# A change to a kernel

A Trainium2 kernel in Tile for eight cores. Each change is traced through the code before it is run; then its result is given, and at the end why.

## The inputs

From the reference program:

~~~python
kernel_name = 'mk_seq_postln_d1_jaxref_r8_ee2948'
_drawn_inputs = setup_float32
def setup_float32(seed: int=0):
    np.random.seed(seed)
    _w = jnp.asarray
    def _L0_attn_setup():
        import jax, jax.numpy as jnp
        import numpy as np
        D_MODEL = 128
        N_HEADS = 16
        SEQ_LEN = 256
        BATCH = 4
        D_HEAD = D_MODEL // N_HEADS
        key = jax.random.key(0)
        ks = jax.random.split(key, 5)
        s = 1.0 / np.sqrt(D_MODEL)
        x = jax.random.normal(ks[0], (BATCH, SEQ_LEN, D_MODEL), dtype=jnp.float32)
        W_qkv = jax.random.uniform(ks[1], (3 * D_MODEL, D_MODEL), jnp.float32, -s, s)
        b_qkv = jax.random.uniform(ks[2], (3 * D_MODEL,), jnp.float32, -s, s)
        W_o = jax.random.uniform(ks[3], (D_MODEL, D_MODEL), jnp.float32, -s, s)
        b_o = jax.random.uniform(ks[4], (D_MODEL,), jnp.float32, -s, s)
        return {'x': x, 'W_qkv': W_qkv, 'b_qkv': b_qkv, 'W_o': W_o, 'b_o': b_o}
    _L0_attn_in = _L0_attn_setup()
    def _L0_ffn_setup():
        import jax, jax.numpy as jnp
        import numpy as np
        B, T, D = (2, 256, 128)
        DCD = 512
        RET = 128
        NEXP = 512
        NKEYS = 64
        H = 4
        KPH = 8
        key = jax.random.key(0)
        ks = jax.random.split(key, 10)
        s = lambda k, shape, scale: jax.random.normal(k, shape, jnp.float32) * scale
        return {'hidden_states': jax.random.normal(ks[0], (B, T, D), jnp.float32), 'Wg': s(ks[1], (D, DCD), 0.02), 'bg': jnp.zeros((DCD,), jnp.float32), 'Wu': s(ks[2], (D, DCD), 0.02), 'bu': jnp.zeros((DCD,), jnp.float32), 'Wd': s(ks[3], (DCD, D), 0.02), 'bd': jnp.zeros((D,), jnp.float32), 'Wq': s(ks[4], (D, RET * H), 0.02), 'keys': s(ks[5], (H, NKEYS, 2, RET // 2), 0.02), 'down_embed': s(ks[6], (NEXP, D), 0.02), 'up_embed': s(ks[7], (NEXP, D), 0.02)}
    _L0_ffn_in = _L0_ffn_setup()
    _d = {'L0_attn_x': _L0_attn_in['x'], 'L0_attn_W_qkv': _L0_attn_in['W_qkv'], 'L0_attn_b_qkv': _L0_attn_in['b_qkv'], 'L0_attn_W_o': _L0_attn_in['W_o'], 'L0_attn_b_o': _L0_attn_in['b_o'], 'L0_ffn_Wg': _L0_ffn_in['Wg'], 'L0_ffn_bg': _L0_ffn_in['bg'], 'L0_ffn_Wu': _L0_ffn_in['Wu'], 'L0_ffn_bu': _L0_ffn_in['bu'], 'L0_ffn_Wd': _L0_ffn_in['Wd'], 'L0_ffn_bd': _L0_ffn_in['bd'], 'L0_ffn_Wq': _L0_ffn_in['Wq'], 'L0_ffn_keys': _L0_ffn_in['keys'], 'L0_ffn_down_embed': _L0_ffn_in['down_embed'], 'L0_ffn_up_embed': _L0_ffn_in['up_embed']}
    _x0 = _d['L0_attn_x']
    _d['L0_attn_x'] = jax.random.normal(jax.random.fold_in(jax.random.key(0), 1), (4, 1024, 128), dtype=_x0.dtype)
    del _x0
    return _d
def setup_float32(seed=0):
    import zlib
    import numpy as np
    out = dict(_drawn_inputs(seed))
    spreads = {'L0_ffn_bg': (0.0, 0.8), 'L0_ffn_bu': (0.0, 0.8), 'L0_ffn_bd': (0.0, 0.1)}
    factors = {'L0_ffn_Wg': 4.416,
     'L0_ffn_Wu': 4.35,
     'L0_ffn_Wd': 3.949,
     'L0_ffn_Wq': 8.0,
     'L0_ffn_keys': 8.0,
     'L0_ffn_down_embed': 7.049,
     'L0_ffn_up_embed': 7.42}
    for name, (base, spread) in spreads.items():
        noise = np.random.default_rng([zlib.crc32(name.encode()), seed]).standard_normal(out[name].shape)
        drawn = base * np.exp(spread * noise) if base else spread * noise
        out[name] = jnp.asarray(drawn.astype(out[name].dtype))
    for name, factor in factors.items():
        out[name] = (out[name] * factor).astype(out[name].dtype)
    return out
def setup_inputs():
    return {k: jnp.asarray(v).astype(jnp.bfloat16) for k, v in setup_float32(0).items()}
~~~

## The kernel

This version passes the check below.

~~~python
import contextlib
import ml_dtypes
import numpy as np
from concourse import bass, mybir
from concourse.masks import make_identity
from concourse.replica_groups import get_cc_xor_peer_info
ACT = mybir.ActivationFunctionType
ALU = mybir.AluOpType
AX = mybir.AxisListType
ENG = mybir.EngineType
BF = mybir.dt.bfloat16
F32 = mybir.dt.float32
I32 = mybir.dt.int32
NEG = -1.0e30
EPS = 1e-5
SAFE = 50.0
AHEAD = 300
RT8 = float(1.0 / np.sqrt(8.0))
def input_shard_spec():
    return {"L0_attn_x": (("core_a", "core_b"), None, None)}
def kernel(tc, ins, outs):
    nc = tc.nc
    x = ins["L0_attn_x"]
    out = outs[0]
    bf = ml_dtypes.bfloat16
    k_ = np.arange(128)[:, None]
    i_ = np.arange(64)[None, :]
    cmask = np.stack([np.where(k_ <= 2 * i_ + hf, 0.0, NEG) for hf in (0, 1)]).astype(bf)
    cmask_d = nc.inline_tensor(cmask, name="cmask_c")
    kidx_d = nc.inline_tensor(np.arange(1024, dtype=np.float32)[None, :], name="kidx_c")
    p_ = np.arange(128)[:, None]
    fc = np.concatenate(
        [
            ((p_ % 32) // 8 == np.arange(4)[None, :]),
            (p_ // 8 == np.arange(16)[None, :]),
            (p_ // 32 == np.arange(4)[None, :]),
            np.stack([2 * p_ + hf + 256 * np.arange(4)[None, :] for hf in (0, 1)], axis=2).reshape(128, 8),
        ],
        axis=1,
    ).astype(np.float32)
    fc_d = nc.inline_tensor(fc, name="fc_c")
    with (
        tc.sbuf_pool(name="const", bufs=1) as cp,
        tc.sbuf_pool(name="work", bufs=2) as wp,
        tc.sbuf_pool(name="pp", bufs=6) as pp,
        tc.psum_pool(name="ps_s", bufs=2) as ps_s,
        tc.psum_pool(name="ps_o", bufs=1) as ps_o,
        tc.psum_pool(name="ps_f", bufs=1) as ps_f,
        tc.psum_pool(name="ps_m", bufs=2) as ps_m,
    ):
        half_pool = nc.gpsimd.partition_id() & 1
        half_dve = nc.vector.partition_id() & 1
        def mm(shape, dt=F32, front=False):
            if front:
                t = ps_f.tile([128, 512], F32, name="mf", tag="mf")
            else:
                t = ps_m.tile([128, 512], F32, name="mm", tag="mm")
            v = t[:] if dt == F32 else t[:].bitcast(dt)
            return v[: shape[0], : shape[1]]
        ident = cp.tile([128, 128], BF, name="ident")
        wqkv = cp.tile([128, 3, 128], BF, name="wqkv")
        xn = cp.tile([128, 4, 2, 128], BF, name="xn")
        cm = cp.tile([128, 64], BF, name="cm")
        cms = cp.tile([128, 2, 64], BF, name="cms")
        kidx = cp.tile([128, 1024], F32, name="kidx")
        fct = cp.tile([128, 32], F32, name="fct")
        bqkv = cp.tile([128, 3], BF, name="bqkv")
        rows = cp.tile([128, 1280], BF, name="rows")
        va = cp.tile([128, 8, 16, 9], BF, name="va")
        pz = [cp.tile([128, 16, 128], BF, name=f"pz{t}") for t in range(2)]
        kTg = cp.tile([128, 4, 1024], BF, name="kTg")
        ones = cp.tile([128, 128], BF, name="ones")
        mhalf = cp.tile([128, 1], F32, name="mhalf")
        warm = cp.tile([128, 1], F32, name="warm")
        epst = cp.tile([128, 1], F32, name="epst")
        xr = x[0].rearrange("(c p two) d -> p c two d", two=2, p=128)
        nc.sync.dma_start(out=xn[:, 0:1], in_=xr[:, 0:1])
        nc.scalar.dma_start(out=wqkv[:], in_=ins["L0_attn_W_qkv"][:, :].rearrange("(a p) d -> p a d", p=128))
        nc.scalar.dma_start(out=cms[:], in_=cmask_d[:, :, :].rearrange("o p d -> p o d"))
        nc.sync.dma_start(out=xn[:, 1:4], in_=xr[:, 1:4])
        with nc.allow_non_contiguous_dma(reason="bias columns"):
            nc.gpsimd.dma_start(out=bqkv[:], in_=ins["L0_attn_b_qkv"][:].rearrange("(a p) -> p a", p=128))
        nc.gpsimd.dma_start(out=fct[:], in_=fc_d[:, :])
        make_identity(nc, ident[:])
        jm = fct[:, 0:4]
        hm = fct[:, 4:20]
        gm = fct[:, 20:24]
        last_key = fct[:, 24:32].rearrange("p (t two) -> p t two", two=2)
        wqm = cp.tile([128, 576], BF, name="wqm")
        wkm = cp.tile([128, 640], BF, name="wkm")
        zero = cp.tile([128, 512], BF, name="zero")
        nc.vector.memset(zero[:].bitcast(F32), 0.0)
        nc.vector.memset(mhalf[:], -0.5)
        nc.gpsimd.memset(epst[:], EPS)
        nc.scalar.activation(warm[:], mhalf[:], ACT.Exp)
        nc.vector.memset(wqm[:].bitcast(F32), 0.0)
        nc.vector.memset(wkm[:].bitcast(F32), 0.0)
        nc.vector.memset(rows[:].bitcast(F32), 0.0)
        nc.vector.memset(pz[0][:, :, 0:64], 0.0)
        bqf = cp.tile([128, 3], F32, name="bqf")
        bqm = cp.tile([128, 4], F32, name="bqm")
        bkm = cp.tile([128, 4], F32, name="bkm")
        nc.gpsimd.tensor_copy(bqf[:], bqkv[:])
        nc.gpsimd.tensor_copy(cm[:], cms[:, bass.ds(half_pool, 1), :].rearrange("p o d -> p (o d)"))
        nc.gpsimd.tensor_tensor(bqm[:], jm, bqf[:, 0:1].to_broadcast([128, 4]), op=ALU.mult)
        nc.gpsimd.tensor_tensor(bkm[:], gm, bqf[:, 1:2].to_broadcast([128, 4]), op=ALU.mult)
        nc.gpsimd.memset(va[:, :, :, 8], 1.0)
        nc.gpsimd.memset(ones[:], 1.0)
        nc.gpsimd.memset(kTg[:, :, 512:1024], 0.0)
        nc.gpsimd.memset(pz[1][:, :, 0:64], 0.0)
        def keep_busy(n, rhs=None, d=None, n_cols=512):
            if d is None:
                d = ps_s.tile([128, 2, 512], F32, name="s", tag="s")
            for i in range(n):
                nc.tensor.matmul(
                    d[:, i % 2, 0:n_cols], lhsT=zero[:, 0:128], rhs=zero[:] if rhs is None else rhs, start=True, stop=True
                )
        wo = cp.tile([128, 128], BF, name="wo")
        nc.sync.dma_start(out=wo[:], in_=ins["L0_attn_W_o"][:, :])
        wq = cp.tile([128, 4, 2, 64], BF, name="wq")
        for p in range(2):
            nc.sync.dma_start(
                out=wq[:, :, p, :], in_=ins["L0_ffn_Wq"][:, p * 256 : (p + 1) * 256].rearrange("d (h n) -> d h n", h=4)
            )
        keys = cp.tile([128, 2, 128], BF, name="keys")
        nc.sync.dma_start(
            out=keys[:],
            in_=ins["L0_ffn_keys"][:, :, :, :].rearrange("h k p n -> (h k) (p n)").rearrange("(a q) n -> q a n", q=128),
        )
        de = cp.tile([128, 4, 128], BF, name="de")
        nc.sync.dma_start(out=de[:], in_=ins["L0_ffn_down_embed"][:, :].rearrange("(c p) d -> p c d", p=128))
        nc.sync.dma_start(out=rows[0:1, 1152:1280], in_=ins["L0_attn_b_o"][None, :])
        wg = cp.tile([128, 512], BF, name="wg")
        nc.sync.dma_start(out=wg[:], in_=ins["L0_ffn_Wg"][:, :])
        nc.sync.dma_start(out=rows[0:1, 0:512], in_=ins["L0_ffn_bg"][None, :])
        wu = cp.tile([128, 512], BF, name="wu")
        nc.sync.dma_start(out=wu[:], in_=ins["L0_ffn_Wu"][:, :])
        nc.sync.dma_start(out=rows[0:1, 512:1024], in_=ins["L0_ffn_bu"][None, :])
        wd = cp.tile([128, 4, 128], BF, name="wd")
        nc.sync.dma_start(out=wd[:], in_=ins["L0_ffn_Wd"][:, :].rearrange("(c p) d -> p c d", p=128))
        ue = cp.tile([128, 4, 128], BF, name="ue")
        nc.sync.dma_start(out=ue[:], in_=ins["L0_ffn_up_embed"][:, :].rearrange("(c p) d -> p c d", p=128))
        nc.sync.dma_start(out=rows[0:1, 1024:1152], in_=ins["L0_ffn_bd"][None, :])
        nc.sync.dma_start(out=kidx[:], in_=kidx_d[:, :].to_broadcast([128, 1024]))
        wT = cp.tile([128, 256], BF, name="wT")
        xT = cp.tile([128, 1024], BF, name="xT")
        xTq = cp.tile([128, 512], BF, name="xTq")
        kT = cp.tile([128, 1024], BF, name="kT")
        qm = cp.tile([128, 4, 512], BF, name="qm")
        xq = cp.tile([128, 4, 128], BF, name="xq")
        def transpose_x(c):
            px = mm([128, 256], BF, c == 0)
            for e in range(2):
                nc.tensor.transpose(px[:, e * 128 : (e + 1) * 128], xn[:, c, e, :], ident[:])
            nc.vector.tensor_copy(xTq[:, c * 128 : (c + 1) * 128], px[:, bass.ds(half_dve * 128, 128)])
            nc.scalar.copy(
                xT[:, c * 256 : (c + 1) * 256].rearrange("d (p e) -> d p e", e=2),
                px.rearrange("d (e p) -> d p e", e=2),
            )
        def project_k(c):
            cs = slice(c * 256, (c + 1) * 256)
            pk = mm([128, 256])
            nc.tensor.matmul(pk, lhsT=wT[:, 0:128], rhs=xT[:, cs], start=True, stop=True)
            nc.scalar.activation(kT[:, cs], pk, ACT.Identity, bias=bqf[:, 1:2])
        def spread_k(c):
            cs = slice(c * 256, (c + 1) * 256)
            for g in range(4):
                ps = slice(32 * g, 32 * g + 32)
                nc.sync.dma_start(out=kTg[ps, g, cs], in_=kT[ps, cs])
        def project_spread_k(c):
            cs = slice(c * 256, (c + 1) * 256)
            for b in range(2):
                pk = mm([128, 512]).rearrange("p (g k) -> p g k", g=2)
                for i in range(2):
                    g = 2 * b + i
                    nc.tensor.matmul(
                        pk[:, i, :], lhsT=wkm[:, g * 128 : (g + 1) * 128], rhs=xT[:, cs], start=True, stop=True
                    )
                if c == 0 and b == 0:
                    for g in range(2):
                        nc.scalar.activation(kTg[:, g, cs], pk[:, g, :], ACT.Identity, bias=bkm[:, g : g + 1])
                else:
                    nc.vector.tensor_tensor(
                        kTg[:, 2 * b : 2 * b + 2, cs],
                        pk,
                        bkm[:, 2 * b : 2 * b + 2, None].to_broadcast([128, 2, 256]),
                        op=ALU.add,
                    )
        def gather_k():
            for g in range(4):
                ps = slice(32 * g, 32 * g + 32)
                nc.sync.dma_start(out=kT[ps, 0:512], in_=kTg[ps, g, 0:512])
        def project_q(c):
            pq = mm([128, 512])
            for j in range(4):
                nc.tensor.matmul(
                    pq[:, j * 128 : (j + 1) * 128],
                    lhsT=wqm[:, j * 136 : j * 136 + 128],
                    rhs=xTq[:, c * 128 : (c + 1) * 128],
                    start=True,
                    stop=True,
                )
            nc.vector.tensor_tensor(
                qm[:, :, c * 128 : (c + 1) * 128],
                pq.rearrange("p (j q) -> p j q", j=4),
                bqm[:, :, None].to_broadcast([128, 4, 128]),
                op=ALU.add,
            )
        def project_v(c):
            pv = mm([128, 256])
            for a in range(2):
                cs = slice(c * 256 + a * 128, c * 256 + (a + 1) * 128)
                nc.tensor.matmul(
                    pv[:, a * 128 : (a + 1) * 128], lhsT=xT[:, cs], rhs=wT[:, 128:256], start=True, stop=True
                )
            nc.vector.tensor_copy(
                va[:, 2 * c : 2 * (c + 1), :, 0:8], pv.rearrange("p (a h d) -> p a h d", h=16, d=8)
            )
        def first_block():
            d = ps_s.tile([128, 2, 512], F32, name="s", tag="s")
            keep_busy(5, None, d)
            transpose_x(0)
            pw = ps_o.tile([128, 512], F32, name="o", tag="o")[:].bitcast(BF)[:, 0:384]
            for a in range(3):
                nc.tensor.transpose(pw[:, a * 128 : (a + 1) * 128], wqkv[:, a, :], ident[:])
            nc.vector.tensor_copy(
                wqm[:].rearrange("x (j r) -> x j r", r=144)[:, :, 0:128].rearrange("x j (g k) -> x j g k", k=32)[:, :, :, 0:8],
                pw[:, 0:128].rearrange("x (g j k) -> x j g k", j=4, k=8),
            )
            nc.vector.tensor_copy(
                wkm[:].rearrange("x (g r) -> x g r", r=160)[:, :, 0:32],
                pw[:, 128:256].rearrange("x (g r) -> x g r", r=32),
            )
            keep_busy(4, zero[:, 0:128], d, 128)
            project_q(0)
            project_spread_k(0)
            keep_busy(4, zero[:, 0:128], d, 128)
            nc.vector.tensor_copy(wT[:], pw[:, 128:384])
        def second_block():
            transpose_x(1)
            project_q(1)
            project_spread_k(1)
            gather_k()
            square_q(0)
            square_q(1)
        nc.gpsimd.tensor_copy(xq[:], xn[:, :, bass.ds(half_pool, 1), :].rearrange("p c o d -> p (c o) d"))
        on3 = cp.tile([128, 128], BF, name="on3")
        xqs = cp.tile([128, 128], BF, name="xqs")
        fs = cp.tile([128, 128], BF, name="fs")
        restm = cp.tile([128, 128], BF, name="restm")
        o_tiles = {}
        def scores(t, kt, hh):
            s = ps_s.tile([128, 2, 512], F32, name="s", tag="s")
            diag, diag2 = kt == 2 * t, kt == 2 * t + 1
            w = 64 if diag2 else 128
            lo = t * 128 + 128 - w
            for b in range(2):
                nc.tensor.matmul(
                    s[:, b, 0 : 4 * w].rearrange("p (j q) -> p j q", j=4),
                    lhsT=kTg[:, 2 * hh + b, kt * 128 : (kt + 1) * 128],
                    rhs=qm[:, :, lo : lo + w],
                    start=True,
                    stop=not (diag or diag2),
                    skip_group_check=True,
                )
            for b in range(2):
                if diag or diag2:
                    nc.tensor.matmul(
                        s[:, b, 0 : 4 * w].rearrange("p (j q) -> p j q", j=4)[:, :, 0:64],
                        lhsT=ident[:],
                        rhs=cm[:, None, 0:64].to_broadcast([128, 4, 64]),
                        start=False,
                        stop=True,
                        skip_group_check=True,
                    )
            if diag2:
                p = pz[t % 2][:, 8 * hh : 8 * hh + 8, :]
                nc.scalar.activation(
                    p[:, :, 64:128].rearrange("p (b j) q -> p b j q", b=2),
                    s[:, :, 0:256].rearrange("p b (j q) -> p b j q", j=4),
                    ACT.Exp,
                    scale=RT8,
                )
            else:
                pt_ = pp.tile([128, 8, 128], BF, name="p", tag="p")
                p = pt_[:]
                nc.scalar.activation(p.rearrange("p h q -> p (h q)"), s[:].rearrange("p b q -> p (b q)"), ACT.Exp, scale=RT8)
            return p
        def values(t, kt, hh, p):
            if kt == 0 and hh == 0:
                o_tiles[t] = ps_o.tile([128, 512], F32, name="o", tag="o")[:, 0:144].rearrange("p (h d) -> p h d", d=9)
            o_ps = o_tiles[t]
            for h in range(8):
                nc.tensor.matmul(
                    o_ps[:, hh * 8 + h, :],
                    lhsT=p[:, h, :],
                    rhs=va[:, kt, hh * 8 + h, :],
                    start=kt == 0 and hh == 0 and h == 0,
                    stop=kt == 2 * t + 1 and hh == 1 and h == 7,
                    skip_group_check=True,
                )
        def normalise(t, on):
          with tc.high_priority(offset=AHEAD):
            o_ps = o_tiles[t]
            rec = wp.tile([128, 16], F32, name="rec")
            nc.vector.reciprocal(rec[:], o_ps[:, :, 8])
            nc.vector.tensor_tensor(
                on.rearrange("p (h d) -> p h d", h=16),
                o_ps[:, :, 0:8],
                rec[:, :, None].to_broadcast([128, 16, 8]),
                op=ALU.mult,
            )
        sqq = cp.tile([128, 4, 512], BF, name="sqq")
        sqk = cp.tile([128, 1024], BF, name="sqk")
        hmb = cp.tile([128, 16], BF, name="hmb")
        nq = cp.tile([128, 2, 16], BF, name="nq")
        n2 = cp.tile([16, 2], F32, name="n2")
        n3 = cp.tile([16, 1], F32, name="n3")
        good = cp.tile([128, 1], BF, name="good")
        bad = cp.tile([128, 1], I32, name="bad")
        def square_q(c):
            cs = slice(c * 128, (c + 1) * 128)
            nc.gpsimd.tensor_tensor(sqq[:, :, cs], qm[:, :, cs], qm[:, :, cs], op=ALU.mult)
        def square_k(b):
            cs = slice(b * 512, (b + 1) * 512)
            nc.gpsimd.tensor_tensor(sqk[:, cs], kT[:, cs], kT[:, cs], op=ALU.mult)
        def bound():
            pn2 = mm([128, 192], F32, True)
            for a in range(4):
                for j in range(4):
                    nc.tensor.matmul(
                        pn2[:, a * 16 : (a + 1) * 16],
                        lhsT=sqq[:, j, a * 128 : (a + 1) * 128],
                        rhs=hmb[:],
                        start=j == 0,
                        stop=j == 3,
                    )
            for a in range(8):
                nc.tensor.matmul(
                    pn2[:, 64 + a * 16 : 80 + a * 16],
                    lhsT=sqk[:, a * 128 : (a + 1) * 128],
                    rhs=hmb[:],
                    start=True,
                    stop=True,
                )
            nc.vector.tensor_reduce(
                nq[:, 0], pn2[:, 0:64].rearrange("p (a h) -> p h a", h=16), axis=AX.X, op=ALU.max
            )
            nc.vector.tensor_reduce(
                nq[:, 1], pn2[:, 64:192].rearrange("p (a h) -> p h a", h=16), axis=AX.X, op=ALU.max
            )
            pn3 = mm([16, 256], BF, True)
            for a in range(2):
                nc.tensor.transpose(pn3[:, a * 128 : (a + 1) * 128], nq[:, a], ident[:])
            nc.vector.tensor_reduce(n2[:], pn3.rearrange("p (a t) -> p a t", a=2), axis=AX.X, op=ALU.max)
            nc.vector.tensor_tensor(n3[:], n2[:, 0:1], n2[:, 1:2], op=ALU.mult)
            nc.vector.tensor_scalar(good[0:16], n3[:], 8.0 * SAFE * SAFE, None, op0=ALU.is_le)
            pgd = mm([128, 1], F32, True)
            nc.tensor.matmul(pgd, lhsT=ones[:], rhs=good[:], start=True, stop=True)
            nc.vector.tensor_scalar(bad[:], pgd, 15.5, None, op0=ALU.is_lt)
        def slow_path():
            lastk = wp.tile([128, 4], F32, name="lastk", bufs=1)
            nc.vector.tensor_copy(lastk[:], last_key[:, :, bass.ds(half_dve, 1)].rearrange("p t o -> p (t o)"))
            with tc.For_i(0, 4) as t:
                fut = wp.tile([128, 1024], BF, name="fut", bufs=1)
                nc.vector.tensor_scalar(
                    fut[:], kidx[:], lastk[:, bass.ds(t, 1)], NEG, op0=ALU.is_gt, op1=ALU.mult
                )
                qt = wp.tile([128, 4, 128], BF, name="qt", bufs=1)
                nc.vector.tensor_copy(qt[:], qm[:, :, bass.ds(t * 128, 128)])
                with tc.For_i(0, 4) as g:
                    kg = wp.tile([128, 1024], BF, name="kg", bufs=1)
                    nc.vector.tensor_copy(kg[:], kTg[:, bass.ds(g, 1), :].rearrange("p o k -> p (o k)"))
                    vg = wp.tile([128, 8, 4, 8], BF, name="vg", bufs=1)
                    nc.vector.tensor_copy(vg[:], va[:, :, bass.ds(g * 4, 4), 0:8])
                    with tc.For_i(0, 4) as j:
                        qj = wp.tile([128, 128], BF, name="qj", bufs=1)
                        nc.vector.tensor_copy(qj[:], qt[:, bass.ds(j, 1), :].rearrange("p o q -> p (o q)"))
                        vj = wp.tile([128, 8, 8], BF, name="vj", bufs=1)
                        nc.vector.tensor_copy(vj[:], vg[:, :, bass.ds(j, 1), :].rearrange("p a o d -> p a (o d)"))
                        s = ps_s.tile([128, 2, 512], F32, name="s", tag="s")
                        for c in range(2):
                            ks = slice(c * 512, (c + 1) * 512)
                            nc.tensor.matmul(s[:, c, :], lhsT=qj[:], rhs=kg[:, ks], start=True, stop=False)
                            nc.tensor.matmul(s[:, c, :], lhsT=ident[:], rhs=fut[:, ks], start=False, stop=True)
                        sf = s[:].rearrange("p c k -> p (c k)")
                        m = wp.tile([128, 1], F32, name="m")
                        nc.vector.tensor_reduce(m[:], sf, axis=AX.X, op=ALU.max)
                        nm = wp.tile([128, 1], F32, name="nm")
                        nc.vector.tensor_scalar(nm[:], m[:], -RT8, None, op0=ALU.mult)
                        pq = wp.tile([128, 1024], BF, name="pq")
                        den = wp.tile([128, 1], F32, name="den")
                        nc.scalar.activation(pq[:], sf, ACT.Exp, scale=RT8, bias=nm[:], accum_out=den[:])
                        pt = mm([128, 1024], BF)
                        for kt in range(8):
                            ks = slice(kt * 128, (kt + 1) * 128)
                            nc.tensor.transpose(pt[:, ks], pq[:, ks], ident[:])
                        pT = wp.tile([128, 1024], BF, name="pT")
                        nc.vector.tensor_copy(pT[:], pt)
                        o = mm([128, 8])
                        for kt in range(8):
                            nc.tensor.matmul(
                                o,
                                lhsT=pT[:, kt * 128 : (kt + 1) * 128],
                                rhs=vj[:, kt, :],
                                start=kt == 0,
                                stop=kt == 7,
                            )
                        rec1 = wp.tile([128, 1], F32, name="rec1")
                        nc.vector.reciprocal(rec1[:], den[:])
                        oj = wp.tile([128, 8], BF, name="oj", bufs=1)
                        nc.vector.tensor_scalar(oj[:], o, rec1[:], None, op0=ALU.mult)
                        nc.vector.tensor_copy(on3[:, bass.ds(g * 32 + j * 8, 8)], oj[:])
                nc.vector.tensor_copy(xqs[:], xq[:, bass.ds(t, 1), :].rearrange("p o d -> p (o d)"))
                run(ffn(on3[:], xqs[:], fs[:], keep=kept))
                nc.vector.tensor_copy(fin[:, bass.ds(t, 1), :].rearrange("p o d -> p (o d)"), fs[:])
        woT = cp.tile([128, 128], BF, name="woT")
        wqT = cp.tile([128, 4, 128], BF, name="wqT")
        kbd = cp.tile([128, 4, 2, 64], BF, name="kbd")
        wsim = cp.tile([128, 4, 2, 64], BF, name="wsim")
        deT = cp.tile([128, 512], BF, name="deT")
        wdh = cp.tile([128, 4, 128], BF, name="wdh")
        ueh = cp.tile([128, 4, 128], BF, name="ueh")
        every = cp.tile([128, 4, 8, 128], BF, name="every")
        fin = cp.tile([128, 4, 128], BF, name="fin")
        kept = {
            "hb": cp.tile([128, 128], BF, name="hb3"),
            "hT": cp.tile([128, 128], BF, name="hT3"),
        }
        def weights():
            p1 = mm([128, 128], BF, True)
            nc.tensor.transpose(p1, wo[:], ident[:])
            nc.vector.tensor_copy(woT[:], p1)
            pb = mm([1, 128])
            nc.tensor.matmul(pb, lhsT=bqkv[:, 2:3], rhs=woT[:], start=True, stop=True)
            nc.vector.tensor_tensor(rows[0:1, 1152:1280], pb, rows[0:1, 1152:1280], op=ALU.add)
            p1 = mm([128, 512], BF)
            for h in range(4):
                nc.tensor.transpose(
                    p1[:, h * 128 : (h + 1) * 128], wq[:, h].rearrange("d p n -> d (p n)"), ident[:]
                )
            nc.vector.tensor_copy(wqT[:], p1.rearrange("p (a b) -> p a b", a=4))
            p1 = mm([128, 256], BF, True)
            for a in range(2):
                nc.tensor.transpose(p1[:, a * 128 : (a + 1) * 128], keys[:, a, :], ident[:])
            for p in range(2):
                nc.vector.tensor_copy(
                    kbd[64 * p : 64 * p + 64, :, p, :],
                    p1[64 * p : 64 * p + 64, :].rearrange("n (h k) -> n h k", h=4),
                )
            p1 = mm([128, 512])
            for h in range(4):
                nc.tensor.matmul(
                    p1[:, h * 128 : (h + 1) * 128],
                    lhsT=wqT[:, h, :],
                    rhs=kbd[:, h, :, :].rearrange("n p k -> n (p k)"),
                    start=True,
                    stop=True,
                )
            nc.vector.tensor_copy(wsim[:].rearrange("p a b c -> p (a b c)"), p1)
            p1 = mm([128, 512], BF)
            for c in range(4):
                nc.tensor.transpose(p1[:, c * 128 : (c + 1) * 128], de[:, c, :], ident[:])
            nc.vector.tensor_copy(deT[:], p1)
        def ln_stats(r, k, act=False):
            st = wp.tile([128, 6], F32, name=f"st_{k}")
            nc.vector.bn_stats(st[:], r)
            mv = wp.tile([128, 2], F32, name=f"mv_{k}")
            nc.vector.bn_aggr(mv[:], st[:])
            rs = wp.tile([128, 1], F32, name=f"rs_{k}")
            if act:
                nc.scalar.activation(rs[:], mv[:, 1:2], ACT.Abs_reciprocal_sqrt, bias=epst[:])
                return mv, rs
            ve = wp.tile([128, 1], F32, name=f"ve_{k}")
            nc.gpsimd.tensor_scalar(ve[:], mv[:, 1:2], EPS, None, op0=ALU.add)
            nc.gpsimd.tensor_tensor(rs[:], ve[:], mhalf[:], op=ALU.pow)
            return mv, rs
        def ln_apply(r, o, mv, rs):
            nc.vector.tensor_scalar(o, r, mv[:, 0:1], rs[:], op0=ALU.subtract, op1=ALU.mult)
        def select(h, ph, ee, top, sp):
            eh = ee[:, h].rearrange("p i j -> p (i j)")
            nc.vector.scalar_tensor_tensor(
                ph[:, h, :],
                in0=eh,
                scalar=top[:, h, 7:8],
                in1=eh,
                op0=ALU.is_ge,
                op1=ALU.mult,
                accum_out=sp[:, h : h + 1],
            )
        def rest(sp, rz):
            st = wp.tile([128, 1], F32, name="st1")
            sz = wp.tile([128, 4], F32, name="sz")
            nc.vector.scalar_tensor_tensor(
                sz[:], in0=sp[:], scalar=-1.0, in1=rz[:], op0=ALU.mult, op1=ALU.mult, accum_out=st[:]
            )
            nc.vector.tensor_scalar(restm[:, 127:128], st[:], 4.0, None, op0=ALU.add)
        def table_weights(pt, ph, dg, h, first, final, c0=0, nc_=4):
            for i in range(nc_):
                c = c0 + i
                nc.tensor.matmul(
                    pt[:, i * 128 : (i + 1) * 128],
                    lhsT=ph[:, h, c * 128 : (c + 1) * 128],
                    rhs=dg[:, h, :],
                    start=first,
                    stop=final and c < 3,
                    skip_group_check=True,
                )
        def down(py, hb, au):
            nc.tensor.matmul(py, lhsT=ones[:], rhs=rows[:, 1024:1152], start=True, stop=False)
            nc.tensor.matmul(py, lhsT=ident[:], rhs=hb[:], start=False, stop=False)
            for c in range(4):
                nc.tensor.matmul(py, lhsT=au[:, c * 128 : (c + 1) * 128], rhs=wdh[:, c, :], start=False, stop=False)
        def ffn(on, xres, dst, keep=None):
            with tc.high_priority(offset=AHEAD):
                p1 = mm([128, 128], BF, True)
                nc.tensor.transpose(p1, on, ident[:])
                oT = wp.tile([128, 128], BF, name="oT")
                nc.vector.tensor_copy(oT[:], p1)
                p2 = mm([128, 128], F32, True)
                nc.tensor.matmul(p2, lhsT=ones[:], rhs=rows[:, 1152:1280], start=True, stop=False)
                nc.tensor.matmul(p2, lhsT=ident[:], rhs=xres, start=False, stop=False)
                nc.tensor.matmul(p2, lhsT=oT[:], rhs=woT[:], start=False, stop=True)
                mv, rs = ln_stats(p2, 0)
            yield
            with tc.high_priority(offset=AHEAD):
                hb = keep["hb"] if keep else wp.tile([128, 128], BF, name="hb")
                ln_apply(p2, hb[:], mv, rs)
                p1 = mm([128, 128], BF, True)
                nc.tensor.transpose(p1, hb[:], ident[:])
                hT = keep["hT"] if keep else wp.tile([128, 128], BF, name="hT")
                nc.vector.tensor_copy(hT[:], p1)
            yield
            with tc.high_priority(offset=AHEAD):
                p1 = mm([128, 512], F32, True)
                nc.tensor.matmul(p1, lhsT=hT[:], rhs=wsim[:].rearrange("p a b c -> p (a b c)"), start=True, stop=True)
                sim = p1.rearrange("q (a b c) -> q a b c", a=4, b=2)
                mx = wp.tile([128, 4, 2, 8], F32, name="mx")
                for h in range(4):
                    for p in range(2):
                        nc.vector.max(mx[:, h, p, :], sim[:, h, p, :])
                z = wp.tile([128, 4, 88], F32, name="z")
                e = wp.tile([128, 4, 88], F32, name="e")
                nc.vector.tensor_tensor(
                    z[:, :, 24:88], sim[:, :, 1, :], mx[:, :, 1, 0:1].to_broadcast([128, 4, 64]), op=ALU.subtract
                )
                nc.vector.tensor_tensor(
                    z[:, :, 0:8], sim[:, :, 0, 0:8], mx[:, :, 0, 0:1].to_broadcast([128, 4, 8]), op=ALU.subtract
                )
                nc.vector.tensor_tensor(
                    z[:, :, 8:24].rearrange("p h (a k) -> p h a k", a=2),
                    mx[:],
                    mx[:, :, :, 0:1].to_broadcast([128, 4, 2, 8]),
                    op=ALU.subtract,
                )
            yield
            pg = mm([128, 512])
            for c in range(4):
                cs = slice(c * 128, (c + 1) * 128)
                nc.tensor.matmul(pg[:, cs], lhsT=rows[:, cs], rhs=ones[:], start=True, stop=False)
                nc.tensor.matmul(pg[:, cs], lhsT=wg[:, cs], rhs=hT[:], start=False, stop=True)
            tg = wp.tile([128, 512], BF, name="tg")
            nc.scalar.activation(tg[:], pg, ACT.Tanh, scale=0.5)
            ag = wp.tile([128, 512], BF, name="ag")
            nc.vector.scalar_tensor_tensor(ag[:], in0=tg[:], scalar=1.0, in1=pg, op0=ALU.add, op1=ALU.mult)
            yield
            pu = mm([128, 512])
            for c in range(4):
                cs = slice(c * 128, (c + 1) * 128)
                nc.tensor.matmul(
                    pu[:, cs], lhsT=rows[:, 512 + c * 128 : 512 + (c + 1) * 128], rhs=ones[:], start=True, stop=False
                )
                nc.tensor.matmul(pu[:, cs], lhsT=wu[:, cs], rhs=hT[:], start=False, stop=True)
            au = wp.tile([128, 512], BF, name="au")
            nc.vector.tensor_tensor(au[:], ag[:], pu, op=ALU.mult)
            yield
            nc.scalar.activation(e[:], z[:], ACT.Exp)
            pr = wp.tile([128, 4, 8, 8], F32, name="pr")
            nc.vector.tensor_tensor(
                pr[:],
                e[:, :, 8:16, None].to_broadcast([128, 4, 8, 8]),
                e[:, :, None, 16:24].to_broadcast([128, 4, 8, 8]),
                op=ALU.mult,
            )
            top = wp.tile([128, 4, 8], F32, name="top")
            for h in range(4):
                nc.vector.max(top[:, h, :], pr[:, h, :, :])
            ee = wp.tile([128, 4, 8, 64], F32, name="ee")
            for h in range(4):
                nc.gpsimd.tensor_tensor(
                    ee[:, h],
                    e[:, h, 0:8, None].to_broadcast([128, 8, 64]),
                    e[:, h, None, 24:88].to_broadcast([128, 8, 64]),
                    op=ALU.mult,
                )
            zs = wp.tile([128, 4], F32, name="zs")
            nc.vector.tensor_reduce(zs[:], top[:], axis=AX.X, op=ALU.add)
            rz = wp.tile([128, 4], F32, name="rz")
            nc.vector.reciprocal(rz[:], zs[:])
            yield
            pe = mm([128, 512])
            for c in range(4):
                cs = slice(c * 128, (c + 1) * 128)
                nc.tensor.matmul(pe[:, cs], lhsT=deT[:, cs], rhs=hT[:], start=True, stop=True)
            te = wp.tile([128, 512], BF, name="te")
            nc.scalar.activation(te[:], pe, ACT.Tanh, scale=0.5)
            ph = wp.tile([128, 4, 512], BF, name="ph")
            sp = wp.tile([128, 4], F32, name="sp")
            ae = wp.tile([128, 512], BF, name="ae")
            nc.vector.scalar_tensor_tensor(ae[:], in0=te[:], scalar=1.0, in1=pe, op0=ALU.add, op1=ALU.mult)
            yield
            dg = wp.tile([128, 4, 128], BF, name="dg")
            for h in range(4):
                nc.vector.tensor_scalar(dg[:, h, :], ident[:], rz[:, h : h + 1], None, op0=ALU.mult)
            for h in range(4):
                select(h, ph, ee, top, sp)
            yield
            rest(sp, rz)
            yield
            pt = mm([128, 512])
            for h in range(4):
                table_weights(pt, ph, dg, h, h == 0, h == 3)
            nc.tensor.matmul(
                pt[:, 384:512], lhsT=restm[:], rhs=ident[:], start=False, stop=True, skip_group_check=True
            )
            yield
            ce = wp.tile([128, 512], BF, name="ce")
            nc.vector.tensor_tensor(ce[:], ae[:], pt, op=ALU.mult)
            yield
            py = mm([128, 128])
            down(py, hb, au)
            for c in range(4):
                nc.tensor.matmul(py, lhsT=ce[:, c * 128 : (c + 1) * 128], rhs=ueh[:, c, :], start=False, stop=c == 3)
            mv, rs = ln_stats(py, 1)
            ln_apply(py, dst, mv, rs)
        def last_front(on, xres):
            p1 = mm([128, 128], BF, True)
            nc.tensor.transpose(p1, on, ident[:])
            p2 = ps_o.tile([128, 512], F32, name="o", tag="o")[:, 0:128]
            nc.tensor.matmul(p2, lhsT=ones[:], rhs=rows[:, 1152:1280], start=True, stop=False)
            nc.tensor.matmul(p2, lhsT=ident[:], rhs=xres, start=False, stop=False)
            nc.scalar.activation(warm[:], on[:, 0:1], ACT.Abs_reciprocal_sqrt, scale=0.0, bias=epst[:])
            keep_busy(1, on[:, None, :].to_broadcast([128, 4, 128]))
            oT = wp.tile([128, 128], BF, name="oT")
            nc.scalar.copy(oT[:], p1)
            nc.tensor.matmul(p2, lhsT=oT[:], rhs=woT[:], start=False, stop=True)
            with tc.high_priority(offset=-3000):
                keep_busy(3, oT[:, None, :].to_broadcast([128, 4, 128]))
            mv, rs = ln_stats(p2, 0, True)
            nc.scalar.activation(warm[:], rs[:], ACT.Exp, scale=0.0)
            hb = kept["hb"]
            ln_apply(p2, hb[:], mv, rs)
            p1 = mm([128, 128], BF, True)
            nc.tensor.transpose(p1, hb[:], ident[:])
            hT = kept["hT"]
            nc.vector.tensor_copy(hT[:], p1)
        def last_back(dst):
            hT = kept["hT"]
            au = wp.tile([128, 512], BF, name="au")
            ae = wp.tile([128, 512], BF, name="ae")
            ph = wp.tile([128, 4, 512], BF, name="ph")
            dg = wp.tile([128, 4, 128], BF, name="dg")
            spare = ps_s.tile([128, 2, 512], F32, name="s", tag="s")
            pair = ps_s.tile([128, 2, 512], F32, name="s", tag="s")
            hT4 = hT[:, None, :].to_broadcast([128, 4, 128])
            ps = ps_o.tile([128, 512], F32, name="o", tag="o")
            for b in range(2):
                nc.tensor.matmul(
                    ps[:, b * 256 : (b + 1) * 256],
                    lhsT=hT[:],
                    rhs=wsim[:, 2 * b : 2 * b + 2].rearrange("p a b c -> p (a b c)"),
                    start=True,
                    stop=True,
                )
            pg = mm([128, 512])
            pu = pair[:, 0, :]
            pe = pair[:, 1, :]
            for c in range(4):
                cs = slice(c * 128, (c + 1) * 128)
                nc.tensor.matmul(pg[:, cs], lhsT=rows[:, cs], rhs=ones[:], start=True, stop=False)
                nc.tensor.matmul(pg[:, cs], lhsT=wg[:, cs], rhs=hT[:], start=False, stop=True)
            for c in range(4):
                cs = slice(c * 128, (c + 1) * 128)
                nc.tensor.matmul(
                    pu[:, cs], lhsT=rows[:, 512 + c * 128 : 512 + (c + 1) * 128], rhs=ones[:], start=True, stop=False
                )
                nc.tensor.matmul(pu[:, cs], lhsT=wu[:, cs], rhs=hT[:], start=False, stop=True)
            for c in range(4):
                cs = slice(c * 128, (c + 1) * 128)
                nc.tensor.matmul(pe[:, cs], lhsT=deT[:, cs], rhs=hT[:], start=True, stop=True)
            keep_busy(9, hT4, spare)
            sim = wp.tile([128, 4, 2, 64], F32, name="sim")
            mx = wp.tile([128, 4, 2, 8], F32, name="mx")
            z = wp.tile([128, 4, 88], F32, name="z")
            e = wp.tile([128, 4, 88], F32, name="e")
            p1h = ps[:].rearrange("q (a b c) -> q a b c", a=4, b=2)
            for b in range(2):
                hs = slice(2 * b, 2 * b + 2)
                nc.scalar.copy(sim[:, hs], p1h[:, hs])
                for h in range(2 * b, 2 * b + 2):
                    for p in range(2):
                        nc.vector.max(mx[:, h, p, :], sim[:, h, p, :])
                nc.gpsimd.tensor_tensor(
                    z[:, hs, 24:88], sim[:, hs, 1, :], mx[:, hs, 1, 0:1].to_broadcast([128, 2, 64]), op=ALU.subtract
                )
            nc.vector.tensor_tensor(
                z[:, :, 8:24].rearrange("p h (a k) -> p h a k", a=2),
                mx[:],
                mx[:, :, :, 0:1].to_broadcast([128, 4, 2, 8]),
                op=ALU.subtract,
            )
            nc.vector.tensor_tensor(
                z[:, :, 0:8], sim[:, :, 0, 0:8], mx[:, :, 0, 0:1].to_broadcast([128, 4, 8]), op=ALU.subtract
            )
            tg = wp.tile([128, 512], BF, name="tg")
            nc.scalar.activation(tg[:], pg, ACT.Tanh, scale=0.5)
            pus = wp.tile([128, 512], F32, name="pus", bufs=1)
            nc.scalar.copy(pus[:], pu)
            ag = wp.tile([128, 512], BF, name="ag")
            nc.vector.scalar_tensor_tensor(ag[:], in0=tg[:], scalar=1.0, in1=pg, op0=ALU.add, op1=ALU.mult)
            nc.scalar.activation(e[:], z[:], ACT.Exp)
            ee = wp.tile([128, 4, 8, 64], F32, name="ee")
            for h in range(3):
                n = 6 if h == 0 else 8
                nc.gpsimd.tensor_tensor(
                    ee[:, h, 0:n],
                    e[:, h, 0:n, None].to_broadcast([128, n, 64]),
                    e[:, h, None, 24:88].to_broadcast([128, n, 64]),
                    op=ALU.mult,
                )
            nc.gpsimd.tensor_tensor(au[:], ag[:], pus[:], op=ALU.mult)
            for h, i in [(0, 6), (0, 7)] + [(3, i) for i in range(8)]:
                nc.scalar.activation(ee[:, h, i, :], e[:, h, 24:88], ACT.Copy, scale=e[:, h, i : i + 1])
            pr = wp.tile([128, 4, 8, 8], F32, name="pr")
            nc.vector.tensor_tensor(
                pr[:],
                e[:, :, 8:16, None].to_broadcast([128, 4, 8, 8]),
                e[:, :, None, 16:24].to_broadcast([128, 4, 8, 8]),
                op=ALU.mult,
            )
            top = wp.tile([128, 4, 8], F32, name="top")
            for h in range(4):
                nc.vector.max(top[:, h, :], pr[:, h, :, :])
            zs = wp.tile([128, 4], F32, name="zs")
            nc.vector.tensor_reduce(zs[:], top[:], axis=AX.X, op=ALU.add)
            sp = wp.tile([128, 4], F32, name="sp")
            rz = wp.tile([128, 4], F32, name="rz")
            select(0, ph, ee, top, sp)
            nc.vector.reciprocal(rz[:], zs[:])
            te = wp.tile([128, 512], BF, name="te")
            for h in (0, 1, 3, 2):
                if h == 3:
                    nc.scalar.activation(te[:], pe, ACT.Tanh, scale=0.5)
                nc.scalar.activation(dg[:, h, :], ident[:], ACT.Copy, scale=rz[:, h : h + 1])
            nc.scalar.activation(warm[:], epst[:], ACT.Abs_reciprocal_sqrt)
            for h in (1, 3, 2):
                select(h, ph, ee, top, sp)
            nc.vector.scalar_tensor_tensor(ae[:], in0=te[:], scalar=1.0, in1=pe, op0=ALU.add, op1=ALU.mult)
            rest(sp, rz)
            keep_busy(2, ph[:, 0, :], spare)
            halves = [
                mm([128, 256], F32, True),
                ps_o.tile([128, 512], F32, name="o", tag="o")[:, 0:256],
            ]
            for h in (0, 1, 3, 2):
                if h == 1:
                    keep_busy(1, ph[:, 1, :], spare)
                for b in range(2):
                    table_weights(halves[b], ph, dg, h, h == 0, h == 2, 2 * b, 2)
            nc.tensor.matmul(
                halves[1][:, 128:256], lhsT=restm[:], rhs=ident[:], start=False, stop=True, skip_group_check=True
            )
            py = mm([128, 128])
            down(py, kept["hb"], au)
            ce = wp.tile([128, 512], BF, name="ce")
            for b in range(2):
                cs = slice(b * 256, (b + 1) * 256)
                nc.vector.tensor_tensor(ce[:, cs], ae[:, cs], halves[b], op=ALU.mult)
            for c in range(4):
                nc.tensor.matmul(py, lhsT=ce[:, c * 128 : (c + 1) * 128], rhs=ueh[:, c, :], start=False, stop=c == 3)
            mv, rs = ln_stats(py, 1, True)
            ln_apply(py, dst, mv, rs)
        def run(*chains):
            chains = list(chains)
            while chains:
                chains = [c for c in chains if next(c, chains) is not chains]
        def store(t):
            ov = out[:, t * 256 : (t + 1) * 256, :].rearrange("b (p two) d -> p b (two d)", two=2)
            nc.sync.dma_start(out=ov, in_=every[:, t].rearrange("p (b two) d -> p b (two d)", two=2))
        def send(t, cc):
            cc.remote_dma_broadcast_einops(
                every[:, t], fin[:, t], remote_sem=cc.sems[t], repeat="R p f -> S p R f"
            )
        def receive(t, cc):
            cc.wait_inc(cc.sems[t], 16, acquire=[every[:, t]])
            store(t)
        def send_last(cc):
            sem = cc.sems[3]
            for arm in tc.SwitchCoreId([ENG.Pool], n=128):
                r = arm.logical % 8
                if r == 0:
                    cc.wait_inc(sem, 80, acquire=[every[:, 3, 1:8, :]])
                else:
                    peer = get_cc_xor_peer_info(arm.logical, r)
                    cc.remote_dma(
                        every[:, 3, r, :],
                        every[:, 3, 0, :],
                        remote_sem=sem,
                        pid=peer.peer_pid,
                        routing_id=peer.peer_routing_id,
                        dma_engine_mask=peer.peer_dma_mask,
                    )
            store(3)
        def finish_first(cc):
            for t in range(3):
                receive(t, cc)
        with tc.block(schedule_with_timeline_sim=True):
            first_block()
            nc.vector.memset(good[:], 0.0)
            nc.gpsimd.tensor_copy(hmb[:], hm)
            nc.gpsimd.memset(kbd[:].rearrange("p a b c -> p (a b c)").bitcast(F32), 0.0)
            nc.gpsimd.memset(restm[:].bitcast(F32), 0.0)
            nc.gpsimd.memset(every[:].rearrange("p a b c -> p (a b c)").bitcast(F32), 0.0)
            units = [(t, kt, hh) for t in range(4) for kt in range(2 * t + 2) for hh in range(2)]
            pend = []
            chains = []
            loads = []
            def behind(on):
                stack = contextlib.ExitStack()
                for i in loads if on else []:
                    stack.enter_context(tc.issue_after(i))
                return stack
            def advance():
                for c in list(chains):
                    if next(c, chains) is chains:
                        chains.remove(c)
            def issue(n):
                with behind(n >= 36), tc.high_priority(offset=3 * AHEAD) if n >= 36 else contextlib.nullcontext():
                    pend.append((units[n], scores(*units[n])))
            def flush():
                u, p = pend.pop(0)
                if u[0] == 3 and u[1] >= 5:
                    with tc.high_priority(offset=3 * AHEAD):
                        values(*u, p)
                else:
                    values(*u, p)
                t, kt, hh = u
                if kt == 2 * t + 1 and hh == 1:
                    if t < 3:
                        on = wp.tile([128, 128], BF, name="on")
                        normalise(t, on[:])
                        chains.append(ffn(on[:], xq[:, t, :], fin[:, t, :]))
                    else:
                        normalise(t, on3[:])
                        with behind(True), tc.high_priority(offset=3 * AHEAD):
                            last_front(on3[:], xq[:, 3, :])
            issue(0)
            issue(1)
            second_block()
            project_v(0)
            project_v(1)
            issue(2)
            issue(3)
            weights()
            for n in range(4, len(units)):
                issue(n)
                if n == 5 or n == 8:
                    c = 2 if n == 5 else 3
                    transpose_x(c)
                    project_q(c)
                    project_k(c)
                    spread_k(c)
                    project_v(c)
                    square_q(c)
                if n == 8:
                    square_k(0)
                    square_k(1)
                if n == 6:
                    nc.gpsimd.tensor_scalar(wdh[:], wd[:], 0.5, 0.0, op0=ALU.mult, op1=ALU.add)
                    nc.gpsimd.tensor_scalar(ueh[:], ue[:], 0.5, 0.0, op0=ALU.mult, op1=ALU.add)
                if n == 11:
                    with tc.high_priority(offset=AHEAD):
                        bound()
                if n == 20:
                    with tc.high_priority(offset=AHEAD):
                        traced = nc.cur_bb.bb.instructions
                        before = {i.name for i in traced}
                        flag = nc.values_load(bad[0:1, 0:1], min_val=0, max_val=1)
                        loads.extend(i for i in nc.cur_bb.bb.instructions if i.name not in before)
                while len(pend) > 2:
                    flush()
                advance()
                if n >= 26:
                    advance()
            while pend:
                flush()
            run(*chains)
        with tc.collective(replica_groups=[list(range(8))], shared_outs=[every[:]], sems=4) as cc:
            with tc.If(flag > 0):
                slow_path()
            with tc.manual_schedule():
                for t in range(3):
                    send(t, cc)
                finish_first(cc)
                last_back(every[:, 3, 0, :])
            send_last(cc)
~~~

## The check

Each version is built for the chip and then run in the instruction-level simulator with its race detector on. The run must end, and the outputs must be finite and agree with the reference within bounds. A version can fail by a data race, a semaphore race, a deadlock, NaN or inf, wrong values, a read of memory that it has not written, or a refusal by the build. The simulator fills memory that was never written with NaN and refuses most reads of bytes that still belong to an earlier tile. Tile gives a tile its slot at its first write; tiles of one tag take their slots in the order in which the code first writes them, while other ready work may be reordered; a deadlock over slots is found when the kernel is built. The race detector takes semaphore waits and drains, with what follows from them, as order. Queue order serves between TensorE's matmuls and transposes, except in the row-tile case below; on another engine it does not order a compute instruction's write after an earlier compute instruction's read, whatever the distance. It also counts as data races, when nothing orders them, two engines on one PSUM bank and 32-partition quadrant, reads included; two matmuls from different row tiles of one tiling mode into one bank and quadrant; and two Pool instructions in which different Q7 cores both read or both write the same 16 partitions, the cores being counted from each operand's start partition. A wait on an engine's compute instruction covers its earlier compute instructions. Most reads of SBUF or PSUM bytes last written under another tensor's name are refused, padding included.

## Change 1, to the kernel above

~~~diff
--- before.py
+++ after.py
@@ -511,7 +511,7 @@
             nc.tensor.matmul(py, lhsT=ident[:], rhs=hb[:], start=False, stop=False)
             for c in range(4):
                 nc.tensor.matmul(py, lhsT=au[:, c * 128 : (c + 1) * 128], rhs=wdh[:, c, :], start=False, stop=False)
-        def ffn(on, xres, dst, keep=None):
+        def ffn(on, xres, dst, keep=None, aside=False):
             with tc.high_priority(offset=AHEAD):
                 p1 = mm([128, 128], BF, True)
                 nc.tensor.transpose(p1, on, ident[:])
@@ -632,7 +632,10 @@
             for c in range(4):
                 nc.tensor.matmul(py, lhsT=ce[:, c * 128 : (c + 1) * 128], rhs=ueh[:, c, :], start=False, stop=c == 3)
             mv, rs = ln_stats(py, 1)
-            ln_apply(py, dst, mv, rs)
+            if aside:
+                nc.gpsimd.tensor_scalar(dst, py, mv[:, 0:1], rs[:], op0=ALU.subtract, op1=ALU.mult)
+            else:
+                ln_apply(py, dst, mv, rs)
         def last_front(on, xres):
             p1 = mm([128, 128], BF, True)
             nc.tensor.transpose(p1, on, ident[:])
@@ -849,7 +852,7 @@
                     if t < 3:
                         on = wp.tile([128, 128], BF, name="on")
                         normalise(t, on[:])
-                        chains.append(ffn(on[:], xq[:, t, :], fin[:, t, :]))
+                        chains.append(ffn(on[:], xq[:, t, :], fin[:, t, :], aside=t == 2))
                     else:
                         normalise(t, on3[:])
                         with behind(True), tc.high_priority(offset=3 * AHEAD):
~~~

### Trace

1. The diff, hunk by hunk.
 - Hunk 1: `ffn` gains a parameter `aside=False`. No buffer is touched.
 - Hunk 2: at the end of `ffn`, with `aside` true, `ln_apply(py, dst, mv, rs)` on VectorE is replaced by `nc.gpsimd.tensor_scalar(dst, py, mv[:, 0:1], rs[:], ...)`. It reads `py`, `mv_1` and `rs_1`, and writes `dst`.
 - Hunk 3: the chain for unit tile t passes `aside=t == 2`, so dst is `fin[:, 2, :]` for the true case.

2. Is the new branch ever traced? `units` covers t in 0..3, with 4, 8, 12 and 16 entries, 40 in all. The last entry of t=2 is (2, 5, 1), index 4+8+12-1 = 23. `flush` reaches it when `len(pend) > 2` after `issue(25)`: pend then holds 23, 24 and 25, and 23 is popped. There `kt == 2 * t + 1` gives 5 == 5 and hh is 1, so the `t < 3` arm appends `ffn(on[:], xq[:, 2, :], fin[:, 2, :], aside=True)`. `advance()` and at the end `run(*chains)` drive every generator to its end. The branch is therefore traced once. For t=0 (index 3) and t=1 (index 11), `aside` is False and `ln_apply` stays. In `slow_path` the call `ffn(on3[:], xqs[:], fs[:], keep=kept)` leaves the default False.

3. Where does `py` live? `py = mm([128, 128])` has front False, so `mm` takes `t = ps_m.tile([128, 512], F32, name="mm", tag="mm")`, and `ps_m` is `tc.psum_pool(name="ps_m", bufs=2)`. `v = t[:]` is sliced to 128 by 128 and returned. No copy to SBUF lies between: `down(py, hb, au)` and the four `ce`/`ueh` matmuls write it, and `ln_stats(py, 1)` reads it through `nc.vector.bn_stats(st[:], r)`. So `py` in the new line is a PSUM view.

4. May the Pool engine read it? The Trainium skill's PSUM page states that GpSimd can neither read nor write PSUM, and that any GpSimd operation with a PSUM operand fails the back end's verifier. The new instruction names its engine, `nc.gpsimd`, so no engine choice can route it to VectorE. The operand is illegal on every schedule, whatever the timing.

5. Does the existing kernel contain a Pool instruction on PSUM that would contradict this? The Pool calls are checked.
 - `nc.gpsimd.tensor_scalar(ve[:], mv[:, 1:2], ...)` and `nc.gpsimd.tensor_tensor(rs[:], ve[:], mhalf[:], op=ALU.pow)` read SBUF tiles of `wp` and `cp`.
 - `z` is formed on Pool in `last_back` from `sim`, which `nc.scalar.copy(sim[:, hs], p1h[:, hs])` first brought out of PSUM.
 - `au` on Pool reads `pus`, filled by `nc.scalar.copy(pus[:], pu)`, and not `pu`.
 All of them take SBUF operands, and the copies to `sim` and `pus` are made just where a Pool operation follows. The new line has no such copy.

6. The other operands. `mv[:, 0:1]` and `rs[:]` are [128, 1] F32 in SBUF, written by `bn_aggr` and by the Pool `pow`; `fin[:, 2, :]` is BF in SBUF. These are legal for Pool. `rs` is written and then read on Pool over the same partitions, so each Q7 core reads its own 16; Tile tracks the dependency as well. The arithmetic, (py - mean) * rs, matches `ln_apply`, so values would not change if it could run.

7. Later readers of `fin[:, 2]`: `send(2, cc)` reads it after the block, and `slow_path` may rewrite it. The writer merely moves to Pool, under the same tile name, so tracked dependencies cover it. Slots: no tile is added; the release of the `mm` slot would wait on a Pool reader instead of `ln_apply` on VectorE, beside `bn_stats`, and that reader waits on `py`, `mv` and `rs`, all traced before it, so a cycle is not likely.

8. Weighing. One fault is found, certain on every schedule: a GpSimd instruction with a PSUM input, traced once for t=2. It is met while the kernel is built, ahead of any simulated race or value. The ordering, slot and value suspicions close. The forecast is a refusal by the build over `py` as an operand of `nc.gpsimd.tensor_scalar`.

Verdict before the run: the build refuses it (chance of passing: 2 in 100).

### Result

The version was refused by the build.

~~~text
ValueError: I-1291 (InstTensorScalarPtr): ins[0], tensor 'mm_1272', is in PSUM, which the Pool engine (nc.gpsimd) cannot read or write, and the compiler refuses it. Issue this instruction on nc.vector or nc.scalar, or give it a tensor in SBUF
~~~

## Why change 1 failed

Another version passed the same check. Against the failing version:

~~~diff
--- before.py
+++ after.py
@@ -511,7 +511,7 @@
             nc.tensor.matmul(py, lhsT=ident[:], rhs=hb[:], start=False, stop=False)
             for c in range(4):
                 nc.tensor.matmul(py, lhsT=au[:, c * 128 : (c + 1) * 128], rhs=wdh[:, c, :], start=False, stop=False)
-        def ffn(on, xres, dst, keep=None, aside=False):
+        def ffn(on, xres, dst, keep=None, root=False):
             with tc.high_priority(offset=AHEAD):
                 p1 = mm([128, 128], BF, True)
                 nc.tensor.transpose(p1, on, ident[:])
@@ -631,11 +631,10 @@
             down(py, hb, au)
             for c in range(4):
                 nc.tensor.matmul(py, lhsT=ce[:, c * 128 : (c + 1) * 128], rhs=ueh[:, c, :], start=False, stop=c == 3)
-            mv, rs = ln_stats(py, 1)
-            if aside:
-                nc.gpsimd.tensor_scalar(dst, py, mv[:, 0:1], rs[:], op0=ALU.subtract, op1=ALU.mult)
-            else:
-                ln_apply(py, dst, mv, rs)
+            mv, rs = ln_stats(py, 1, root)
+            if root:
+                nc.scalar.activation(warm[:], rs[:], ACT.Exp, scale=0.0)
+            ln_apply(py, dst, mv, rs)
         def last_front(on, xres):
             p1 = mm([128, 128], BF, True)
             nc.tensor.transpose(p1, on, ident[:])
@@ -650,7 +649,6 @@
             with tc.high_priority(offset=-3000):
                 keep_busy(3, oT[:, None, :].to_broadcast([128, 4, 128]))
             mv, rs = ln_stats(p2, 0, True)
-            nc.scalar.activation(warm[:], rs[:], ACT.Exp, scale=0.0)
             hb = kept["hb"]
             ln_apply(p2, hb[:], mv, rs)
             p1 = mm([128, 128], BF, True)
@@ -852,7 +850,7 @@
                     if t < 3:
                         on = wp.tile([128, 128], BF, name="on")
                         normalise(t, on[:])
-                        chains.append(ffn(on[:], xq[:, t, :], fin[:, t, :], aside=t == 2))
+                        chains.append(ffn(on[:], xq[:, t, :], fin[:, t, :], root=t == 2))
                     else:
                         normalise(t, on3[:])
                         with behind(True), tc.high_priority(offset=3 * AHEAD):
~~~

The changed `ffn` ends, for `aside=t == 2`, in `nc.gpsimd.tensor_scalar(dst, py, mv[:, 0:1], rs[:], op0=ALU.subtract, op1=ALU.mult)`. Its `py` comes from `py = mm([128, 128])`, and `mm` returns a slice of a `ps_m` tile, a PSUM pool tile named `mm`. The message names `ins[0]`, tensor `mm_1272`, in PSUM, on the Pool engine: this operand. The branch is traced once, when unit (2, 5, 1) is flushed and the chain for t = 2 runs to its end.

The rule comes from the message and agrees with the Trainium skill's PSUM page: GpSimd neither reads nor writes PSUM, and such an operation is refused. Naming `nc.gpsimd` leaves no other engine to choose.

The repair removes the Pool line, and `ln_apply(py, dst, mv, rs)` on VectorE, which may read PSUM, serves all chains again. That cures the fault. The `root` path and its `ACT.Exp` on `warm` are a separate change and have no part in the refusal.

On a chip. The build refuses this version, so no program exists and nothing reaches a chip.

The trace in hindsight. The forecast was right, by the real cause. Step 3 placed `py` in PSUM and step 4 applied the engine rule; step 2 showed that the branch is really traced, at index 23 of 40, after `issue(25)`. The counts 4, 8, 12 and 16 hold on a recount.



The result settles the operand's legality only. Step 6's equal arithmetic and step 7's view of slots and of readers of `fin[:, 2]` are not run, since the build stopped first.

To carry over. When an instruction on a PSUM matmul result is moved to `nc.gpsimd`, trace each operand back through its helper to the pool that made it. A view from a PSUM pool must first be brought to SBUF, as `pus` and `sim` are in this kernel.
